# A change to a kernel

A Trainium2 kernel in Tile. Each change is traced through the code before it is run; then its result is given, and at the end why.

## The inputs

The reference program's inputs, by name, type and shape:

~~~text
x: float32 [2, 2048, 512]
ctx_1024: float32 [2, 128, 512]
mask_BxSxS2_ik1: int32 [2, 2048, 128]
L0_xattn_Wq: float32 [512, 1024]
L0_xattn_bq: float32 [1024]
L0_xattn_Wk: float32 [512, 1024]
L0_xattn_bk: float32 [1024]
L0_xattn_Wv: float32 [512, 1024]
L0_xattn_bv: float32 [1024]
L0_xattn_Wo: float32 [1024, 512]
L0_xattn_bo: float32 [512]
L0_xattn_gamma: float32 [512]
L0_xattn_beta: float32 [512]
L1_xattn_Wq: float32 [512, 512]
L1_xattn_Wk: float32 [512, 512]
L1_xattn_Wv: float32 [512, 512]
L1_xattn_Wo: float32 [512, 512]
L1_xattn_bo: float32 [512]
L1_xattn_ln_gamma: float32 [512]
L1_xattn_ln_beta: float32 [512]
~~~

## The kernel

This version passes the check below.

~~~python
import math
from contextlib import ExitStack
import concourse.bass as bass
import concourse.tile as tile
from concourse import mybir
from concourse.masks import make_identity
from concourse._compat import with_exitstack
F32 = mybir.dt.float32
AF = mybir.ActivationFunctionType
ALU = mybir.AluOpType
AX = mybir.AxisListType
PSUM = bass.MemoryType.PSUM
DRAM = bass.MemoryType.DRAM
P = 128
TB = 512
NQ = TB // P
EPS_LN = 1e-5
EPS_SM = 1e-15
LAG = 2
@with_exitstack
def two_cross_attentions(
    ctx: ExitStack,
    tc: tile.TileContext,
    x: bass.AP,
    xT: bass.AP,
    cT: bass.AP,
    maskT: bass.AP,
    wq0: bass.AP,
    bq0: bass.AP,
    wk0: bass.AP,
    bk0: bass.AP,
    wv0: bass.AP,
    bv0: bass.AP,
    wo0: bass.AP,
    bo0: bass.AP,
    g0: bass.AP,
    b0: bass.AP,
    g0c: bass.AP,
    b0c: bass.AP,
    wq1: bass.AP,
    wk1: bass.AP,
    wv1: bass.AP,
    wo1: bass.AP,
    bo1: bass.AP,
    g1: bass.AP,
    b1: bass.AP,
    out: bass.AP,
):
    nc = tc.nc
    B, S, D = x.shape
    K = maskT.shape[1]
    E = wq0.shape[1]
    H = 16
    DK = E // H
    HD = D // H
    assert K == P and DK == 64 and HD == 32
    ND = D // P
    NE = E // P
    NG = H // 4
    SPB = S // TB
    NB = B * SPB
    scaling = 1.0 / math.sqrt(HD)
    def where(t):
        return t // SPB, (t % SPB) * TB
    E_ = mybir.EngineType
    ctx.enter_context(
        tc.manual_schedule(engines={E_.PE, E_.Activation, E_.DVE, E_.Pool, E_.SP})
    )
    const = ctx.enter_context(tc.tile_pool(name="const", bufs=1))
    xs = ctx.enter_context(tc.tile_pool(name="xs", bufs=2))
    dram = ctx.enter_context(tc.tile_pool(name="dram", bufs=1, space=DRAM))
    p_sc = ctx.enter_context(tc.tile_pool(name="p_sc", bufs=1, space=PSUM))
    p_mm = ctx.enter_context(tc.tile_pool(name="p_mm", bufs=2, space=PSUM))
    p_av = ctx.enter_context(tc.tile_pool(name="p_av", bufs=2, space=PSUM))
    def sc_tiles(name, shape):
        return [p_sc.tile([P, *shape], F32, tag=f"sc{n}", name=f"{name}_{n}") for n in range(2)]
    def mm_tile(name):
        return p_mm.tile([P, TB], F32, tag="mm", name=name)
    def av_tile(name):
        return p_av.tile([P, TB], F32, tag="av", name=name)
    ident = const.tile([P, P], F32, tag="ident", name="ident")
    make_identity(nc, ident)
    mhalf = const.tile([P, 1], F32, tag="mhalf", name="mhalf")
    nc.vector.memset(mhalf, -0.5)
    ones = const.tile([P, 32], F32, tag="ones", name="ones")
    nc.vector.memset(ones, 1.0)
    idle = mm_tile("idle")
    for _ in range(6):
        nc.tensor.matmul(idle[:, :P], ident, ident, start=True, stop=True)
    one_row = const.tile([4, P], F32, tag="one_row", name="one_row")
    nc.vector.memset(one_row, 1.0)
    sel = const.tile([P, NG, K], F32, tag="sel", name="sel")
    for g in range(NG):
        for r in range(4):
            rows = slice(32 * r, 32 * (r + 1))
            nc.vector.tensor_scalar(
                sel[rows, g, :], ident[rows, 32 * r + g : 32 * r + g + 1].to_broadcast([32, K]),
                -1.0, None, ALU.mult,
            )
    rel = const.tile([P, 1], F32, tag="rel", name="rel")
    ncs = const.tile([P, NB * NE], F32, tag="ncs", name="ncs")
    k1 = const.tile([P, NG, B * K], F32, tag="k1", name="k1")
    v1 = const.tile([P, B, D], F32, tag="v1", name="v1")
    wide = const.tile([P, 2 * ND, TB], F32, tag="wide", name="wq0")
    wq0s = wide.rearrange("p c m -> p (c m)").rearrange("p (c m) -> p c m", c=ND)
    def chunks(w):
        return w.rearrange("(c p) m -> p c m", p=P)
    def columns(pool, v, name, queue=nc.sync):
        sb = pool.tile(list(v.shape), F32, tag=name, name=name)
        queue.dma_start(sb, v)
        return sb
    def row(pool, v, name):
        sb = pool.tile([P, v.shape[1]], F32, tag=name, name=name)
        nc.sync.dma_start(sb, v.partition_broadcast(P).rearrange("p o m -> p (o m)"))
        return sb
    u_dram = {
        (t, g): dram.tile([P, 2 * TB], F32, tag=f"u_{t}_{g}", name=f"u_{t}_{g}")
        for t in range(NB)
        for g in range(NG)
    }
    top_dram = {
        (t, g): dram.tile([P, 2], F32, tag=f"top_{t}_{g}", name=f"top_{t}_{g}")
        for t in range(NB)
        for g in range(NG)
    }
    rows_dram = [dram.tile([2 * NG, 4, TB], F32, tag=f"rows_{t}", name=f"rows_{t}") for t in range(NB)]
    halves = [range(0, NB // 2), range(NB // 2, NB)]
    den_dram = [
        dram.tile([len(h) * H, TB], F32, tag=f"den_{n}", name=f"den_{n}") for n, h in enumerate(halves)
    ]
    r_dram = [
        dram.tile([len(h) * H, TB], F32, tag=f"r_{n}", name=f"r_{n}") for n, h in enumerate(halves)
    ]
    def den_rows(of, t, g):
        r0 = (t % (NB // 2)) * H + 4 * g
        return of[t // (NB // 2)][r0 : r0 + 4, :]
    fours = ctx.enter_context(tc.tile_pool(name="fours", bufs=4))
    big = ctx.enter_context(tc.tile_pool(name="big", bufs=4))
    eight = ctx.enter_context(tc.tile_pool(name="eight", bufs=8))
    four = ctx.enter_context(tc.tile_pool(name="four", bufs=4))
    uTs, rs, zs, ys, open0 = {}, {}, {}, {}, {}
    def fetch_u(t, g):
        u = big.tile([P, 2, TB], F32, tag="big", name=f"uT_{t}_{g}")
        nc.sync.dma_start(u.rearrange("p j q -> p (j q)"), u_dram[t, g])
        uTs[t, g] = u
    def fetch_r(t, g):
        r = four.tile([P, TB], F32, tag="q", name=f"r_{t}_{g}")
        nc.sync.dma_start(r, den_rows(r_dram, t, g).unsqueeze(1).to_broadcast([4, 32, TB]))
        rs[t, g] = r
    def normalise(t, g):
        u, r = uTs[t, g], rs.pop((t, g))
        nc.gpsimd.tensor_tensor(u, u, r.unsqueeze(1).to_broadcast([P, 2, TB]), ALU.mult)
    def load_residual(t, i):
        b, q0 = where(t)
        z = eight.tile([P, D], F32, tag="z", name=f"z_{t}_{i}")
        nc.sync.dma_start(z, x[b, q0 + i * P : q0 + (i + 1) * P, :])
        zs[t, i] = z
    def residual(t, i):
        nc.gpsimd.tensor_tensor(zs[t, i], zs[t, i], bo0s, ALU.add)
    all_sums = {}
    def sums0(n, pool, tag, bufs):
        all_sums[n] = pool.tile([P, TB], F32, tag=tag, bufs=bufs, name=f"sums0_{n}")
        nc.sync.dma_start(all_sums[n][n * P // 2 : (n + 1) * P // 2, :], den_dram[n])
    def reciprocals0(n):
        rows = slice(n * P // 2, (n + 1) * P // 2)
        sums = all_sums[n][rows, :]
        nc.vector.tensor_scalar(sums, sums, rel[rows, :], None, ALU.add)
        nc.vector.reciprocal(sums, sums)
        nc.sync.dma_start(r_dram[n], sums)
    with tc.tile_pool(name="w1", bufs=1) as w1, tc.tile_pool(name="a2", bufs=2) as a2, tc.tile_pool(
        name="a3", bufs=3
    ) as a3, tc.tile_pool(name="a4", bufs=4) as a4:
        cTs = w1.tile([P, ND, B * K], F32, tag="cT", name="cT")
        first = w1.tile([P, 2 * ND, TB], F32, tag="first", name="wk0")
        wk0s = first.rearrange("p c m -> p (c m)").rearrange("p (c m) -> p c m", c=ND)
        W = 2 * P
        for c in (slice(0, 2), slice(2, 4)):
            nc.scalar.dma_start(cTs[:, c, :], chunks(cT)[:, c, :])
            nc.sync.dma_start(wk0s[:, c, :P], chunks(wk0)[:, c, :P])
        nc.sync.dma_start(wk0s[:, :, P : 2 * P], chunks(wk0)[:, :, P : 2 * P])
        nc.sync.dma_start(wk0s[:, :, 2 * P : 4 * P], chunks(wk0)[:, :, 2 * P : 4 * P])
        bk0s = columns(w1, bk0, "bk0", nc.scalar)
        bq0s = columns(w1, bq0, "bq0", nc.scalar)
        def load_x(t):
            b, q0 = where(t)
            xt = xs.tile([P, ND, TB], F32, tag="xt", name=f"xt_{t}")
            nc.sync.dma_start(xt, xT[b, :, q0 : q0 + TB].rearrange("(c p) q -> p c q", p=P))
            return xt
        def load_mask(t):
            b, q0 = where(t)
            m = a4.tile([P, TB], F32, tag="mask", name=f"mask_{t}")
            nc.gpsimd.dma_start(m, maskT[b, :, q0 : q0 + TB])
            return m
        masks = {0: load_mask(0)}
        xts = {0: load_x(0)}
        wv0s = []
        for n in range(E // W):
            at = slice(n * W, (n + 1) * W)
            if n == 2:
                for c in range(ND):
                    w = big.tile([P, 2, TB], F32, tag="big", name=f"wv0_{c}")
                    wv0s.append(w.rearrange("p n q -> p (n q)"))
                    nc.sync.dma_start(wv0s[c], wv0[c * P : (c + 1) * P, :])
                bv0s = row(w1, bv0, "bv0")
            if n > 1:
                nc.sync.dma_start(wk0s[:, :, at], chunks(wk0)[:, :, at])
            nc.sync.dma_start(wq0s[:, :, at], chunks(wq0)[:, :, at])
        k0 = w1.tile([P, NE, B * K], F32, tag="k0", name="k0")
        v0 = w1.tile([P, B, E], F32, tag="v0", name="v0")
        def keys0(e):
            ps = mm_tile(f"psk0_{e}")
            for c in range(ND):
                nc.tensor.matmul(
                    ps[:, : B * K], wk0s[:, c, e * P : (e + 1) * P], cTs[:, c, :],
                    start=(c == 0), stop=(c == ND - 1),
                )
            nc.scalar.activation(
                k0[:, e, :], ps[:, : B * K], AF.Identity, bias=bk0s[:, e : e + 1]
            )
        def values0(b, n):
            ps = mm_tile(f"psv0_{b}_{n}")
            at = slice(n * TB, (n + 1) * TB)
            for c in range(ND):
                nc.tensor.matmul(
                    ps, cTs[:, c, b * K : (b + 1) * K], wv0s[c][:, at],
                    start=(c == 0), stop=(c == ND - 1),
                )
            nc.vector.tensor_tensor(v0[:, b, at], ps, bv0s[:, at], ALU.add)
        def queries0(t, e):
            ps = mm_tile(f"psq0_{t}_{e}")
            for c in range(ND):
                nc.tensor.matmul(
                    ps, wq0s[:, c, e * P : (e + 1) * P], xts[t][:, c, :],
                    start=(c == 0), stop=(c == ND - 1),
                )
            q = four.tile([P, TB], F32, tag="q", name=f"q0_{t}_{e}")
            nc.scalar.activation(q, ps, AF.Identity, bias=bq0s[:, e : e + 1])
            return q
        tops0, probs0 = {}, {}
        last4 = w1.tile([P, 4], F32, tag="last4", name="last4")
        order = [(t, g) for t in range(NB) for g in range(NG)]
        def scores0(t, g, qs):
            b, _ = where(t)
            st = sc_tiles(f"st_{t}_{g}", [2, TB])
            for n, q in enumerate(qs):
                for j in range(2):
                    rows = slice(j * DK, (j + 1) * DK)
                    nc.tensor.matmul(
                        st[n][:, j, :], k0[rows, 2 * g + n, b * K : (b + 1) * K], q[rows, :],
                        start=True, stop=True,
                    )
            pair = fours.tile([P, 2, 2, TB], F32, tag="p1", name=f"sm_{t}_{g}")
            n0 = 2 * (order.index((t, g)) - len(order) + 2)
            if n0 >= 0:
                top = last4[:, n0 : n0 + 2]
            else:
                top = a2.tile([P, 2], F32, tag="top", name=f"top_{t}_{g}")
            for n in range(2):
                sm = pair[:, n]
                nc.vector.tensor_tensor_reduce(
                    out=sm, in0=st[n], in1=masks[t].unsqueeze(1).to_broadcast([P, 2, TB]),
                    scale=1.0, scalar=-3.4028234e38, op0=ALU.mult, op1=ALU.max,
                    accum_out=top[:, n : n + 1],
                )
                probs0[t, 2 * g + n] = sm
            if n0 >= 0:
                return
            nc.sync.dma_start(top_dram[t, g], top)
            every = a2.tile([P, 2 * P], F32, tag="every", name=f"every_{t}_{g}")
            flat = top_dram[t, g].rearrange("p n -> (p n)").unsqueeze(0)
            nc.sync.dma_start(every, flat.to_broadcast([P, 2 * P]))
            tops0[t, g] = every
        def exponentials0(t, g):
            i = t * NE + 2 * g
            if (t, g) in tops0:
                top = a2.tile([P, 2], F32, tag="whole", name=f"whole_{t}_{g}")
                every = tops0.pop((t, g)).rearrange("p (q n) -> p n q", n=2)
                nc.vector.tensor_reduce(top, every, AX.X, ALU.max)
                nc.vector.tensor_scalar_mul(ncs[:, i : i + 2], top, -1.0)
            for n in range(2):
                s = probs0[t, 2 * g + n]
                nc.scalar.activation(s, s, AF.Exp, bias=ncs[:, i + n : i + n + 1])
                nc.gpsimd.tensor_tensor(
                    s, s, masks[t].unsqueeze(1).to_broadcast([P, 2, TB]), ALU.mult
                )
        def attend0(t, g):
            b, _ = where(t)
            p = [probs0[t, 2 * g + j // 2][:, j % 2, :] for j in range(4)]
            ps = av_tile(f"den0_{t}_{g}")
            for j in range(4):
                nc.tensor.matmul(ps[32 * j : 32 * (j + 1), :], ones, p[j], start=True, stop=True)
            den = a4.tile([P, TB], F32, tag="den", name=f"dens0_{t}_{g}")
            nc.scalar.copy(den, ps)
            u = a3.tile([P, 2, TB], F32, tag="u", name=f"u0_{t}_{g}")
            for half in range(2):
                ps = av_tile(f"psu0_{t}_{g}_{half}")
                for j in range(4):
                    d = (4 * g + j) * DK + half * 32
                    nc.tensor.matmul(
                        ps[32 * j : 32 * (j + 1), :], v0[:, b, d : d + 32], p[j],
                        start=True, stop=True,
                    )
                nc.scalar.copy(u[:, half, :], ps)
            nc.sync.dma_start(
                den_rows(den_dram, t, g), den.rearrange("(j n) q -> j n q", n=32)[:, 0, :]
            )
            nc.sync.dma_start(u_dram[t, g], u.rearrange("p j q -> p (j q)"))
        bo0s, g0s, b0s = row(const, bo0, "bo0"), row(const, g0, "g0"), row(const, b0, "b0")
        bo1s, g1s, b1s = row(w1, bo1, "bo1"), row(const, g1, "g1"), row(const, b1, "b1")
        b0cs = columns(const, b0c, "b0c")
        g0cs = columns(const, g0c, "g0c")
        wo0s = []
        def load_wo0(n):
            w = xs.tile([P, ND, TB], F32, tag="xt", name=f"wo0_{n}")
            nc.sync.dma_start(w, chunks(wo0)[:, n * ND : (n + 1) * ND, :])
            return w
        for j, (t, g) in enumerate(order):
            if g == 0 and t + 1 < NB:
                xts[t + 1] = load_x(t + 1)
                masks[t + 1] = load_mask(t + 1)
            if t == 0 and g != 1:
                for e in range(4) if g == 0 else (2 * g, 2 * g + 1):
                    keys0(e)
            if j in (1, 9):
                for n in range(E // TB):
                    values0(j // 9, n)
            if j == 4:
                w = w1.tile([P, 2 * ND, TB], F32, tag="first", name="wkv1")
                wk1s, wv1s = w[:, :ND, :], w[:, ND:, :]
                nc.sync.dma_start(wk1s, chunks(wk1))
                nc.sync.dma_start(wv1s, chunks(wv1))
            if j == 24:
                sums0(0, w1, "sums0", 1)
            if 24 < j < 29:
                fetch_u(0, j - 25)
            if j == 29:
                wo0s.append(load_wo0(0))
            if j == 5:
                nc.gpsimd.tensor_tensor(b0s, b0s, bo1s, ALU.add)
            qs = [queries0(t, 2 * g), queries0(t, 2 * g + 1)]
            if LAG <= j < len(order) - LAG:
                attend0(*order[j - LAG])
            if 1 <= j < len(order) - 1:
                exponentials0(*order[j - 1])
            scores0(t, g, qs)
        wq1s, wo1s = wide[:, :ND, :], wide[:, ND:, :]
        wo0s.append(load_wo0(1))
        def values1(b):
            ps = mm_tile(f"psv1_{b}")
            for c in range(ND):
                nc.tensor.matmul(
                    ps, cTs[:, c, b * K : (b + 1) * K], wv1s[:, c, :],
                    start=(c == 0), stop=(c == ND - 1),
                )
            nc.scalar.copy(v1[:, b, :], ps)
        def keys1(g):
            ps = mm_tile(f"psk1_{g}")
            for c in range(ND):
                nc.tensor.matmul(
                    ps[:, : B * K], wk1s[:, c, g * P : (g + 1) * P], cTs[:, c, :],
                    start=(c == 0), stop=(c == ND - 1),
                )
            nc.scalar.copy(k1[:, g, :], ps[:, : B * K])
        two_ncs = w1.tile([P, NB * NE, 2], F32, tag="two_ncs", name="two_ncs")
        nM = w1.tile([P, 1], F32, tag="nM", name="nM")
        for i in range(NQ):
            load_residual(0, i)
        attend0(*order[-4])
        residual(0, 0)
        tr = av_tile("trtop")
        nc.tensor.transpose(tr[:4, :P], last4, ident)
        last = w1.tile([4, 1], F32, tag="last", name="last")
        nc.vector.tensor_reduce(last, tr[:4, :P], AX.X, ALU.max)
        diag = w1.tile([4, 4], F32, tag="diag", name="diag")
        nc.vector.tensor_scalar(diag, ident[:4, :4], last, -1.0, ALU.mult, ALU.mult)
        keys1(0)
        ps = av_tile("whole")
        nc.tensor.matmul(ps[:, :4], one_row, diag, start=True, stop=True)
        nc.vector.tensor_copy(ncs[:, NB * NE - 4 :], ps[:, :4])
        nc.vector.tensor_copy(two_ncs, ncs.unsqueeze(2).to_broadcast([P, NB * NE, 2]))
        nc.vector.tensor_reduce(nM, ncs, AX.X, ALU.min)
        exponentials0(*order[-2])
        keys1(1)
        trc = av_tile("trc")
        nc.tensor.transpose(trc[:, :P], two_ncs.rearrange("p i j -> p (i j)"), ident)
        nc.vector.tensor_scalar(rel, trc[:, 0:1], nM, 80.0, ALU.subtract, ALU.min)
        nc.scalar.activation(rel, rel, AF.Exp)
        nc.vector.tensor_scalar_mul(rel, rel, EPS_SM)
        attend0(*order[-3])
        exponentials0(*order[-1])
        reciprocals0(0)
        for g in range(NG):
            fetch_r(0, g)
            normalise(0, g)
        keys1(2)
        keys1(3)
        nc.sync.dma_start(wq1s, chunks(wq1))
        residual(0, 1)
        values1(0)
        attend0(*order[-2])
        values1(1)
        attend0(*order[-1])
        residual(0, 2)
        residual(0, 3)
    two = ctx.enter_context(tc.tile_pool(name="two", bufs=2))
    three = ctx.enter_context(tc.tile_pool(name="three", bufs=3))
    one = ctx.enter_context(tc.tile_pool(name="one", bufs=1))
    late = ctx.enter_context(tc.tile_pool(name="late", bufs=12))
    small = ctx.enter_context(tc.tile_pool(name="small", bufs=8))
    def statistics(z, name, scaled=True):
        bn = small.tile([P, 6], F32, tag="bn", name=f"bn{name}")
        nc.vector.bn_stats(bn, z)
        mv = small.tile([P, 2], F32, tag="mv", name=f"mv{name}")
        nc.vector.bn_aggr(mv, bn)
        rstd = small.tile([P, 1], F32, tag="rstd", name=f"rstd{name}")
        nc.vector.tensor_scalar_add(rstd, mv[:, 1:2], EPS_LN)
        nc.gpsimd.tensor_tensor(rstd, rstd, mhalf, ALU.pow)
        if not scaled:
            return rstd, mv[:, 0:1]
        shift = small.tile([P, 1], F32, tag="shift", name=f"shift{name}")
        nc.vector.tensor_scalar_mul(shift, mv[:, 0:1], -1.0)
        nc.gpsimd.tensor_tensor(shift, shift, rstd, ALU.mult)
        return rstd, shift
    def project0(t, i, half):
        if half == 0:
            open0[t, i] = (av_tile if t == 0 and i < 2 else mm_tile)(f"pso0_{t}_{i}")
        ps = open0[t, i]
        for n in range(4 * half, 4 * half + 4):
            nc.tensor.matmul(
                ps, uTs[t, n // 2][:, n % 2, i * P : (i + 1) * P], wo0s[half][:, n % 4, :],
                start=(n == 0), stop=(n == NE - 1),
            )
    def rest0(t, i):
        z = zs[t, i]
        nc.vector.tensor_tensor(z, open0.pop((t, i)), z, ALU.add)
    def moments0(t, i):
        z = zs[t, i]
        zs[t, i] = z, statistics(z, f"0_{t}_{i}")
    def norm0(t, i):
        z, (rstd, shift) = zs[t, i]
        nc.scalar.activation(z, z, AF.Identity, bias=shift, scale=rstd)
        y = late.tile([P, D], F32, tag="y", name=f"y_{t}_{i}")
        nc.gpsimd.tensor_tensor(y, z, g0s, ALU.mult)
        nc.gpsimd.tensor_tensor(y, y, b0s, ALU.add)
        zs[t, i], ys[t, i] = z, y
    yTs, q1s = {}, {}
    def turn(t, half=None):
        if half in (None, 0):
            yTs[t] = one.tile([P, ND, TB], F32, tag="yT", name=f"yT_{t}")
        rows = range(NQ) if half is None else range(2 * half, 2 * half + 2)
        at = slice(rows[0] * P, (rows[-1] + 1) * P)
        for c in range(ND):
            tr = (mm_tile if c % 2 else av_tile)(f"tr_{t}_{c}_{half}")
            for i in rows:
                z = zs[t, i]
                nc.tensor.transpose(tr[:, i * P : (i + 1) * P], z[:, c * P : (c + 1) * P], ident)
            if (half == 1 and c % 2) or (half is None and c == ND - 1):
                nc.vector.tensor_scalar(
                    yTs[t][:, c, at], tr[:, at], g0cs[:, c : c + 1], b0cs[:, c : c + 1],
                    ALU.mult, ALU.add,
                )
            else:
                nc.scalar.activation(
                    yTs[t][:, c, at], tr[:, at], AF.Identity,
                    bias=b0cs[:, c : c + 1], scale=g0cs[:, c : c + 1],
                )
    def queries1(t, g, half=None):
        if g == 0 and half in (None, 0):
            q1s[t] = two.tile([P, NG, TB], F32, tag="q1", name=f"q1_{t}")
        at = slice(0, TB) if half is None else slice(half * TB // 2, (half + 1) * TB // 2)
        ps = mm_tile(f"psq1_{t}_{g}_{half}")
        for c in range(ND):
            nc.tensor.matmul(
                ps[:, at], wq1s[:, c, g * P : (g + 1) * P], yTs[t][:, c, at],
                start=(c == 0), stop=(c == ND - 1),
            )
        nc.scalar.copy(q1s[t][:, g, at], ps[:, at])
    def maxima(t, g):
        b, _ = where(t)
        ps = sc_tiles(f"mx_{t}_{g}", [2, NQ, K])
        for i in range(NQ):
            for r in range(4):
                rows = slice(32 * r, 32 * (r + 1))
                nc.tensor.matmul(
                    ps[r // 2][:, r % 2, i, :], q1s[t][rows, g, i * P : (i + 1) * P],
                    k1[rows, g, b * K : (b + 1) * K], start=True, stop=True,
                )
        to = tops[t % 2].rearrange("p i (r n) -> p r i n", n=32)[:, :, :, g : g + 1]
        to = to.rearrange("p r i o -> p r (i o)")
        nc.vector.tensor_reduce(to[:, 2:], ps[1], AX.X, ALU.max)
        if t == NB - 1:
            nc.vector.tensor_reduce(to[:, :2], ps[0], AX.X, ALU.max)
            return
        e = fours.tile([P, 4, NQ, K], F32, tag="p1", name=f"e_{t}_{g}")
        less = three.tile([P, 2, NQ], F32, tag="less", name=f"less_{t}_{g}")
        nc.vector.tensor_scalar_mul(less, to[:, 2:, :], -scaling)
        for r in range(2, 4):
            for i in range(NQ):
                nc.scalar.activation(
                    e[:, r, i, :], ps[1][:, r - 2, i, :], AF.Exp, bias=less[:, r - 2, i : i + 1],
                    scale=scaling,
                )
        nc.vector.tensor_reduce(to[:, :2], ps[0], AX.X, ALU.max)
        nc.vector.tensor_tensor(
            e[:, :2], ps[0], to[:, :2, :].unsqueeze(3).to_broadcast([P, 2, NQ, K]), ALU.subtract
        )
        nc.scalar.activation(e[:, :2], e[:, :2], AF.Exp, scale=scaling)
        open_x[t, g] = e
    def sums1(t, g):
        to = sums[t % 2].rearrange("p i r n -> p r i n")[:, :, :, g : g + 1]
        nc.vector.tensor_reduce(
            to.rearrange("p r i o -> p r (i o)"), open_x.pop((t, g)), AX.X, ALU.add
        )
    tTs, probs1, open_x = {}, {}, {}
    def shares1(t):
        share = tops[t % 2].rearrange("p i (r n) -> p i r n", n=32)[:, :, :, NG : 2 * NG]
        nc.vector.reciprocal(share, sums[t % 2])
    def turn_maxima(t):
        tr = av_tile(f"trm_{t}")
        for i in range(NQ):
            nc.tensor.transpose(tr[:, i * P : (i + 1) * P], tops[t % 2][:, i, :], ident)
        tT = two.tile([P, TB], F32, tag="tT", name=f"tT_{t}")
        nc.vector.tensor_copy(tT, tr)
        tTs[t] = tT
        if t == NB - 1:
            return
        for r in range(4):
            nc.sync.dma_start(rows_dram[t][:, r, :], tT[32 * r : 32 * r + 2 * NG, :])
        for g in range(NG):
            p1 = fours.tile([P, 2, 2, TB], F32, tag="p1", name=f"p1_{t}_{g}").rearrange("p a b q -> p (a b) q")
            nc.sync.dma_start(p1, rows_dram[t][g].unsqueeze(0).to_broadcast([P, 4, TB]))
            probs1[t, g] = p1
        for g in range(NG):
            fetch_r1(t, g)
    def fetch_r1(t, g):
        r = three.tile([P, TB], F32, tag="r1", bufs=4, name=f"r1_{t}_{g}")
        nc.sync.dma_start(r, rows_dram[t][NG + g].unsqueeze(1).to_broadcast([4, 32, TB]))
        dens1[t, g] = r
    ctxs, dens1 = {}, {}
    def scores1(t, g):
        b, _ = where(t)
        last = t == NB - 1
        ps = sc_tiles(f"s1_{t}_{g}", [2, TB])
        for r in range(4):
            rows = slice(32 * r, 32 * (r + 1))
            nc.tensor.matmul(
                ps[r // 2][:, r % 2, :], k1[rows, g, b * K : (b + 1) * K], q1s[t][rows, g, :],
                start=True, stop=not last,
            )
        if last:
            for r in range(4):
                rows = slice(32 * r, 32 * (r + 1))
                nc.tensor.matmul(
                    ps[r // 2][:, r % 2, :], sel[rows, g, :], tTs[t][rows, :], start=False, stop=True
                )
            p1 = fours.tile([P, 2, 2, TB], F32, tag="p1", name=f"p1_{t}_{g}")
            p1 = p1.rearrange("p a b q -> p (a b) q")
        else:
            p1 = probs1[t, g]
        for n in range(2):
            at = slice(2 * n, 2 * n + 2)
            if last:
                nc.scalar.activation(p1[:, at], ps[n], AF.Exp, scale=scaling)
            else:
                nc.vector.tensor_tensor(p1[:, at], ps[n], p1[:, at], ALU.subtract)
        probs1[t, g] = p1
    def exponentials1(t, g):
        p1 = probs1[t, g]
        nc.scalar.activation(p1, p1, AF.Exp, scale=scaling)
    def attend1(t, g):
        b, _ = where(t)
        p1 = probs1.pop((t, g))
        if g == 0:
            ctxs[t] = two.tile([P, NG, TB], F32, tag="ctx", name=f"ctx_{t}")
        if t == NB - 1:
            ps = av_tile(f"den1_{t}_{g}")
            for r in range(4):
                nc.tensor.matmul(
                    ps[32 * r : 32 * (r + 1), :], ones, p1[:, r, :], start=True, stop=True
                )
            den = three.tile([P, TB], F32, tag="r1", bufs=4, name=f"dens1_{t}_{g}")
            nc.scalar.copy(den, ps)
            dens1[t, g] = den
        ps = av_tile(f"u1_{t}_{g}")
        for r in range(4):
            h = 4 * g + r
            nc.tensor.matmul(
                ps[32 * r : 32 * (r + 1), :], v1[:, b, h * HD : (h + 1) * HD], p1[:, r, :],
                start=True, stop=True,
            )
        if t == NB - 1:
            nc.scalar.copy(ctxs[t][:, g, :], ps)
            return
        nc.vector.tensor_tensor(ctxs[t][:, g, :], ps, dens1.pop((t, g)), ALU.mult)
    def divide1(t, g):
        den = dens1.pop((t, g))
        nc.vector.reciprocal(den, den)
        nc.vector.tensor_tensor(ctxs[t][:, g, :], ctxs[t][:, g, :], den, ALU.mult)
    open1 = {}
    def project1(t, i, part=None):
        if part != 1:
            open1[t, i] = (av_tile if part == 0 and i > 1 else mm_tile)(f"pso1_{t}_{i}")
        ps = open1[t, i]
        gs = range(NG) if part is None else range(2 * part, 2 * part + 2)
        for g in gs:
            nc.tensor.matmul(
                ps, ctxs[t][:, g, i * P : (i + 1) * P], wo1s[:, g, :],
                start=(g == 0), stop=(g == NG - 1),
            )
    def rest1(t, i):
        y = ys[t, i]
        nc.vector.tensor_tensor(y, open1.pop((t, i)), y, ALU.add)
    def moments1(t, i, scaled=True):
        y = ys[t, i]
        ys[t, i] = y, statistics(y, f"1_{t}_{i}", scaled)
    def whiten1(t, i):
        y, (rstd, shift) = ys[t, i]
        nc.scalar.activation(y, y, AF.Identity, bias=shift, scale=rstd)
    def gamma1(t, i):
        nc.gpsimd.tensor_tensor(ys[t, i][0], ys[t, i][0], g1s, ALU.mult)
    def beta1(t, i):
        nc.gpsimd.tensor_tensor(ys[t, i][0], ys[t, i][0], b1s, ALU.add)
    def norm1(t, i):
        whiten1(t, i)
        gamma1(t, i)
        beta1(t, i)
    def norm1_vector(t, i):
        y, (rstd, mean) = ys[t, i]
        nc.vector.scalar_tensor_tensor(
            out=y, in0=y, scalar=mean, in1=g1s, op0=ALU.subtract, op1=ALU.mult
        )
        nc.vector.scalar_tensor_tensor(out=y, in0=y, scalar=rstd, in1=b1s, op0=ALU.mult, op1=ALU.add)
    def store(t, i):
        b, q0 = where(t)
        nc.sync.dma_start(out[b, q0 + i * P : q0 + (i + 1) * P, :], ys.pop((t, i))[0])
    X, M, S, V, E, Y, O, W = maxima, turn_maxima, scores1, attend1, project1, rest1, norm1, store
    U, G, F, A, D0, J, K0, I = (
        sums1, shares1, load_residual, fetch_r, reciprocals0, rest0, moments0, moments1
    )
    C, P1, L, N, R, Pr, Z, T, Q = divide1, exponentials1, fetch_u, normalise, residual, project0, norm0, turn, queries1
    def steps(t):
        n, f, l = t + 1, t + 2, t - 1
        if n == NB:
            return [
                (X, t, 0), (V, l, 3), (E, l - 1, 2), (Y, l - 1, 2), (I, l - 1, 2), (X, t, 1), (E, l - 1, 3),
                (Y, l - 1, 3), (I, l - 1, 3), (O, l - 1, 2), (X, t, 2), (E, l, 0), (Y, l, 0), (I, l, 0),
                (O, l - 1, 3), (W, l - 1, 2), (X, t, 3), (E, l, 1), (M, t), (Y, l, 1), (I, l, 1), (O, l, 0),
                (W, l - 1, 3), (E, l, 2), (Y, l, 2), (I, l, 2), (O, l, 1), (W, l, 0), (S, t, 0), (E, l, 3),
                (Y, l, 3), (I, l, 3), (O, l, 2), (W, l, 1), (S, t, 1), (V, t, 0), (C, t, 0), (O, l, 3),
                (W, l, 2), (S, t, 2), (V, t, 1), (C, t, 1), (S, t, 3), (V, t, 2), (C, t, 2), (W, l, 3),
                (V, t, 3), (C, t, 3),
            ]
        loads = [(F, f, 0), (F, f, 1), (F, f, 2), (F, f, 3), (A, f, 0), (A, f, 1), (A, f, 2), (A, f, 3)]
        fetches = [(L, f, 0), (L, f, 1), (L, f, 2), (L, f, 3)]
        if t == -1:
            return [
                (Pr, n, 0, 0), *loads, (Pr, n, 1, 0), (Pr, n, 2, 0), (Pr, n, 3, 0), *fetches[:2],
                (Pr, n, 0, 1), (J, n, 0), (K0, n, 0), (R, f, 0), (R, f, 1), (Pr, n, 1, 1), (J, n, 1), (K0, n, 1),
                (Z, n, 0), (Pr, n, 2, 1), (J, n, 2), (K0, n, 2), (Z, n, 1), (N, f, 0), (Pr, n, 3, 1), (J, n, 3),
                (K0, n, 3), *fetches[2:], (T, n, 0), (Z, n, 2), (N, f, 1), (Q, n, 0, 0), (Z, n, 3),
                (Q, n, 1, 0), (Q, n, 2, 0), (Q, n, 3, 0), (T, n, 1), (D0, 1), (N, f, 2), (N, f, 3),
                (Q, n, 0, 1), (Q, n, 1, 1), (Q, n, 2, 1), (Q, n, 3, 1), (X, n, 0), (Pr, f, 0, 0),
                (Pr, f, 0, 1), (U, n, 0), (R, f, 2), (R, f, 3),
            ]
        if t == 0:
            return [
                (X, t, 1), (J, n, 0), (K0, n, 0), *loads, (Pr, n, 1, 0), (Z, n, 0), (Pr, n, 1, 1), (U, t, 1),
                (X, t, 2), (J, n, 1), (K0, n, 1), (Pr, n, 2, 0), (Z, n, 1), (Pr, n, 2, 1), (U, t, 2), (X, t, 3),
                (J, n, 2), (Pr, n, 3, 0), (Pr, n, 3, 1), (J, n, 3), *fetches, (U, t, 3), (G, t),
                (K0, n, 2), (K0, n, 3), (T, n, 0), (Z, n, 2), (Q, n, 0, 0), (M, t), (Z, n, 3), (Q, n, 1, 0),
                (Q, n, 2, 0), (Q, n, 3, 0), (T, n, 1), (N, f, 0), (Q, n, 0, 1), (Q, n, 1, 1), (S, t, 0),
                (P1, t, 0), (N, f, 1), (R, f, 0), (Q, n, 2, 1), (S, t, 1), (P1, t, 1), (V, t, 0), (N, f, 2),
                (Pr, f, 0, 0), (S, t, 2), (P1, t, 2), (V, t, 1), (N, f, 3), (Pr, f, 0, 1), (S, t, 3),
                (P1, t, 3), (V, t, 2), (Q, n, 3, 1), (R, f, 1), (R, f, 2),
            ]
        start = [
            (X, t, 0), (J, n, 0), (K0, n, 0), *loads, *([(V, l, 3)] if t == 1 else []), (Pr, n, 1, 0), (Z, n, 0),
            *([(R, n, 2)] if t > 1 else []), (Pr, n, 1, 1), (U, t, 0), (X, t, 1), (J, n, 1), (K0, n, 1),
            (Pr, n, 2, 0), (Z, n, 1), (R, n, 3), (Pr, n, 2, 1), (U, t, 1), (X, t, 2), (J, n, 2), (K0, n, 2),
            (Pr, n, 3, 0), (Z, n, 2), (Pr, n, 3, 1), (U, t, 2), (J, n, 3), *fetches, (X, t, 3), (K0, n, 3),
            (E, l, 0), (Y, l, 0), (U, t, 3), (G, t), (Z, n, 3), (E, l, 1), (Y, l, 1), (I, l, 0), (I, l, 1),
        ]
        if n == NB - 1:
            return start + [
                (T, n), (M, t), (O, l, 0), (Q, n, 0), (O, l, 1), (Q, n, 1), (S, t, 0), (P1, t, 0),
                (Q, n, 2), (S, t, 1), (P1, t, 1), (V, t, 0), (W, l, 0), (Q, n, 3), (S, t, 2), (P1, t, 2),
                (V, t, 1), (W, l, 1), (S, t, 3), (P1, t, 3), (V, t, 2),
            ]
        return start + [
            (N, f, 0), (E, l, 2), (O, l, 0), (M, t), (Y, l, 2), (I, l, 2), (N, f, 1), (E, l, 3), (Y, l, 3),
            (T, n), (I, l, 3), (O, l, 1), (Q, n, 0), (O, l, 2), (N, f, 2), (S, t, 0), (P1, t, 0), (Q, n, 1),
            (N, f, 3), (S, t, 1), (P1, t, 1), (V, t, 0), (O, l, 3), (R, f, 0), (W, l, 0), (Q, n, 2), (S, t, 2),
            (P1, t, 2), (V, t, 1), (W, l, 1), (Q, n, 3), (S, t, 3), (P1, t, 3), (V, t, 2), (W, l, 2),
            (Pr, f, 0, 0), (V, t, 3), (W, l, 3), (Pr, f, 0, 1), (R, f, 1),
        ]
    def go(steps):
        for step, of, *rest in steps:
            if 0 <= of < NB:
                step(of, *rest)
    tops = [one.tile([P, NQ, P], F32, tag=f"tops{n}", name=f"tops{n}") for n in range(2)]
    for n in range(2):
        nc.gpsimd.memset(tops[n], 0.0)
    sums = [one.tile([P, NQ, 4, NG], F32, tag=f"sums{n}", name=f"sums{n}") for n in range(2)]
    sums0(1, three, "r1", 4)
    for t in range(-1, NB):
        go(steps(t))
        if t == -1:
            nc.sync.dma_start(wo1s, chunks(wo1))
    t = NB - 1
    for i in range(NQ):
        project1(t, i, 0)
    for i in range(NQ):
        project1(t, i, 1)
        if i == 1:
            whiten1(t, 0)
            gamma1(t, 0)
        rest1(t, i)
        moments1(t, i, i == 0)
    beta1(t, 0)
    for i in (0, 3, 1, 2):
        if i:
            norm1_vector(t, i)
        store(t, i)
def kernel(**inputs):
    import numpy as np
    import concourse.bacc as bacc
    from concourse.bass_utils import run_bass_kernel_spmd
    a = {k: np.asarray(v) for k, v in inputs.items()}
    x, cx, mask = a["x"], a["ctx_1024"], a["mask_BxSxS2_ik1"]
    def columns(v):
        return v.reshape(-1, P).T
    wo0 = a["L0_xattn_Wo"]
    laid = {
        "x": x,
        "xT": x.transpose(0, 2, 1),
        "cT": cx.reshape(-1, cx.shape[-1]).T,
        "maskT": mask.transpose(0, 2, 1),
        "wq0": a["L0_xattn_Wq"],
        "bq0": columns(a["L0_xattn_bq"]),
        "wk0": a["L0_xattn_Wk"],
        "bk0": columns(a["L0_xattn_bk"]),
        "wv0": a["L0_xattn_Wv"],
        "bv0": a["L0_xattn_bv"][None],
        "wo0": wo0.reshape(4, 4, 2, 32, -1).transpose(0, 2, 1, 3, 4).reshape(wo0.shape),
        "bo0": a["L0_xattn_bo"][None],
        "g0": a["L0_xattn_gamma"][None],
        "b0": a["L0_xattn_beta"][None],
        "g0c": columns(a["L0_xattn_gamma"]),
        "b0c": columns(a["L0_xattn_beta"]),
        "wq1": a["L1_xattn_Wq"].T,
        "wk1": a["L1_xattn_Wk"].T,
        "wv1": a["L1_xattn_Wv"].T,
        "wo1": a["L1_xattn_Wo"].T,
        "bo1": a["L1_xattn_bo"][None],
        "g1": a["L1_xattn_ln_gamma"][None],
        "b1": a["L1_xattn_ln_beta"][None],
    }
    nc = bacc.Bacc("TRN2", target_bir_lowering=False, num_devices=1)
    arrays, args = {}, []
    for name, v in laid.items():
        v = np.ascontiguousarray(v)
        arrays[f"in_{name}_dram"] = v
        args.append(
            nc.dram_tensor(f"in_{name}_dram", v.shape, mybir.dt.from_np(v.dtype), kind="ExternalInput").ap()
        )
    res = nc.dram_tensor("out_0_dram", x.shape, F32, kind="ExternalOutput").ap()
    with tile.TileContext(nc) as tc:
        two_cross_attentions(tc, *args, res)
    r = run_bass_kernel_spmd(nc, [arrays], core_ids=[0])
    return r.results[0]["out_0_dram"]
~~~

## The check

Each version is built for the chip and then run in the instruction-level simulator with its race detector on. The run must end, and the outputs must be finite and agree with the reference within bounds. A version can fail by a data race, a semaphore race, a deadlock, NaN or inf, wrong values, a read of memory that it has not written, or a refusal by the build. The simulator fills memory that was never written with NaN and refuses most reads of bytes that still belong to an earlier tile. Tile gives a tile its slot at its first write; tiles of one tag take their slots in the order in which the code first writes them, while other ready work may be reordered; a deadlock over slots is found when the kernel is built.

## Change 1, to the kernel above

~~~diff
--- before.py
+++ after.py
@@ -16,7 +16,6 @@
 NQ = TB // P
 EPS_LN = 1e-5
 EPS_SM = 1e-15
-LAG = 2
 @with_exitstack
 def two_cross_attentions(
     ctx: ExitStack,
@@ -67,7 +66,7 @@
         tc.manual_schedule(engines={E_.PE, E_.Activation, E_.DVE, E_.Pool, E_.SP})
     )
     const = ctx.enter_context(tc.tile_pool(name="const", bufs=1))
-    xs = ctx.enter_context(tc.tile_pool(name="xs", bufs=2))
+    xs = ctx.enter_context(tc.tile_pool(name="xs", bufs=4))
     dram = ctx.enter_context(tc.tile_pool(name="dram", bufs=1, space=DRAM))
     p_sc = ctx.enter_context(tc.tile_pool(name="p_sc", bufs=1, space=PSUM))
     p_mm = ctx.enter_context(tc.tile_pool(name="p_mm", bufs=2, space=PSUM))
@@ -109,8 +108,8 @@
         sb = pool.tile(list(v.shape), F32, tag=name, name=name)
         queue.dma_start(sb, v)
         return sb
-    def row(pool, v, name):
-        sb = pool.tile([P, v.shape[1]], F32, tag=name, name=name)
+    def row(pool, v, name, tag=None):
+        sb = pool.tile([P, v.shape[1]], F32, tag=tag or name, name=name)
         nc.sync.dma_start(sb, v.partition_broadcast(P).rearrange("p o m -> p (o m)"))
         return sb
     u_dram = {
@@ -183,28 +182,35 @@
         bq0s = columns(w1, bq0, "bq0", nc.scalar)
         def load_x(t):
             b, q0 = where(t)
-            xt = xs.tile([P, ND, TB], F32, tag="xt", name=f"xt_{t}")
-            nc.sync.dma_start(xt, xT[b, :, q0 : q0 + TB].rearrange("(c p) q -> p c q", p=P))
-            return xt
+            pool, tag = (big, "big") if t // 2 % 2 else (xs, "xt")
+            tiles = []
+            for h in range(2):
+                xt = pool.tile([P, 2, TB], F32, tag=tag, name=f"xt_{t}_{h}")
+                rows = xT[b, 2 * h * P : 2 * (h + 1) * P, q0 : q0 + TB]
+                nc.sync.dma_start(xt, rows.rearrange("(c p) q -> p c q", p=P))
+                tiles.append(xt)
+            xts[t] = tiles
         def load_mask(t):
             b, q0 = where(t)
             m = a4.tile([P, TB], F32, tag="mask", name=f"mask_{t}")
             nc.gpsimd.dma_start(m, maskT[b, :, q0 : q0 + TB])
             return m
-        masks = {0: load_mask(0)}
-        xts = {0: load_x(0)}
+        xts = {}
+        masks = {0: load_mask(0), 1: load_mask(1)}
+        load_x(0)
         wv0s = []
         for n in range(E // W):
             at = slice(n * W, (n + 1) * W)
-            if n == 2:
+            if n == 1:
+                load_x(1)
                 for c in range(ND):
                     w = big.tile([P, 2, TB], F32, tag="big", name=f"wv0_{c}")
                     wv0s.append(w.rearrange("p n q -> p (n q)"))
                     nc.sync.dma_start(wv0s[c], wv0[c * P : (c + 1) * P, :])
-                bv0s = row(w1, bv0, "bv0")
+                bv0s = [row(eight, bv0[:, n * TB : (n + 1) * TB], f"bv0_{n}", "z") for n in range(E // TB)]
+            nc.sync.dma_start(wq0s[:, :, at], chunks(wq0)[:, :, at])
             if n > 1:
                 nc.sync.dma_start(wk0s[:, :, at], chunks(wk0)[:, :, at])
-            nc.sync.dma_start(wq0s[:, :, at], chunks(wq0)[:, :, at])
         k0 = w1.tile([P, NE, B * K], F32, tag="k0", name="k0")
         v0 = w1.tile([P, B, E], F32, tag="v0", name="v0")
         def keys0(e):
@@ -225,24 +231,99 @@
                     ps, cTs[:, c, b * K : (b + 1) * K], wv0s[c][:, at],
                     start=(c == 0), stop=(c == ND - 1),
                 )
-            nc.vector.tensor_tensor(v0[:, b, at], ps, bv0s[:, at], ALU.add)
+            nc.vector.tensor_tensor(v0[:, b, at], ps, bv0s[n], ALU.add)
+        s1 = w1.tile([P, NG, 2, P], F32, tag="s1", name="s1")
+        s2 = w1.tile([P, NG, 2, P], F32, tag="s2", name="s2")
+        s4 = w1.tile([P, NG, 2, P], F32, tag="s4", name="s4")
+        db0 = w1.tile([P, NE], F32, tag="db0", name="db0")
+        def halves0(g):
+            return [
+                [wq0s[:, 2 * k : 2 * k + 2, (2 * g + m) * P : (2 * g + m + 1) * P] for k in range(2)]
+                for m in range(2)
+            ]
+        def weight_sums(g):
+            (a11, a12), (a21, a22) = halves0(g)
+            nc.vector.tensor_tensor(s1[:, g], a21, a22, ALU.add)
+            nc.vector.tensor_tensor(a21, a11, a21, ALU.subtract)
+            nc.vector.tensor_tensor(s2[:, g], s1[:, g], a11, ALU.subtract)
+            nc.vector.tensor_tensor(s4[:, g], a12, s2[:, g], ALU.subtract)
+        token_sums = {}
+        def sums_tile(p, n, c):
+            return eight.tile([P, TB], F32, tag="z", name=f"t{n}_{p}_{c}")
+        def token_sums_1(p):
+            (b11, _), (b12, b22) = xts[2 * p], xts[2 * p + 1]
+            for c in range(2):
+                t1, t2 = sums_tile(p, 1, c), sums_tile(p, 2, c)
+                nc.vector.tensor_tensor(t1, b12[:, c], b11[:, c], ALU.subtract)
+                nc.vector.tensor_tensor(t2, b22[:, c], t1, ALU.subtract)
+                token_sums[p, c] = t1, t2
+        def token_sums_2(p):
+            (_, b21), (b12, b22) = xts[2 * p], xts[2 * p + 1]
+            for c in range(2):
+                t1, t2 = token_sums[p, c]
+                nc.vector.tensor_tensor(b12[:, c], b22[:, c], b12[:, c], ALU.subtract)
+                t4 = sums_tile(p, 4, c)
+                nc.vector.tensor_tensor(t4, b21[:, c], t2, ALU.subtract)
+                token_sums[p, c] = t1, t2, t4
+        queries = {}
         def queries0(t, e):
             ps = mm_tile(f"psq0_{t}_{e}")
             for c in range(ND):
                 nc.tensor.matmul(
-                    ps, wq0s[:, c, e * P : (e + 1) * P], xts[t][:, c, :],
+                    ps, wq0s[:, c, e * P : (e + 1) * P], xts[t][c // 2][:, c % 2, :],
                     start=(c == 0), stop=(c == ND - 1),
                 )
             q = four.tile([P, TB], F32, tag="q", name=f"q0_{t}_{e}")
             nc.scalar.activation(q, ps, AF.Identity, bias=bq0s[:, e : e + 1])
-            return q
+            queries[t, e] = q
+        def queries_pair(p, g, between):
+            a, b = 2 * p, 2 * p + 1
+            e0, e1 = 2 * g, 2 * g + 1
+            (a11, a12), (a21, a22) = halves0(g)
+            (b11, b21), (b12, b22) = xts[a], xts[b]
+            t1, t2, t4 = zip(*(token_sums[p, c] for c in range(2)))
+            def product(n, w, x, tile_of):
+                ps = tile_of(f"ps{n}_{p}_{g}")
+                for c in range(2):
+                    nc.tensor.matmul(
+                        ps, w[:, c, :], x[c] if isinstance(x, tuple) else x[:, c, :],
+                        start=(c == 0), stop=(c == 1),
+                    )
+                return ps
+            def q_tile(t, e):
+                queries[t, e] = four.tile([P, TB], F32, tag="q", name=f"q0_{t}_{e}")
+                return queries[t, e]
+            def add(out, ps, sb, bias=None):
+                if bias is None:
+                    nc.vector.tensor_tensor(out, ps, sb, ALU.add)
+                else:
+                    nc.vector.scalar_tensor_tensor(
+                        out=out, in0=ps, scalar=bias, in1=sb, op0=ALU.add, op1=ALU.add
+                    )
+            less1 = db0[:, e0 : e0 + 1]
+            c11 = q_tile(a, e0)
+            ps = product(1, a11, b11, mm_tile)
+            nc.scalar.activation(c11, ps, AF.Identity, bias=bq0s[:, e1 : e1 + 1])
+            c12 = q_tile(b, e0)
+            add(c12, product(6, s2[:, g], t2, mm_tile), c11)
+            c21 = q_tile(a, e1)
+            add(c21, product(7, a21, b12, av_tile), c12)
+            add(c11, product(2, a12, b21, av_tile), c11, less1)
+            between()
+            c22 = q_tile(b, e1)
+            ps = product(5, s1[:, g], t1, mm_tile)
+            add(c22, ps, c21)
+            add(c12, ps, c12, less1)
+            add(c21, product(4, a22, t4, mm_tile), c21)
+            add(c12, product(3, s4[:, g], b22, av_tile), c12)
         tops0, probs0 = {}, {}
         last4 = w1.tile([P, 4], F32, tag="last4", name="last4")
-        order = [(t, g) for t in range(NB) for g in range(NG)]
-        def scores0(t, g, qs):
+        order = [(2 * p + n, g) for p in range(NB // 2) for g in range(NG) for n in range(2)]
+        def scores0(t, g):
             b, _ = where(t)
             st = sc_tiles(f"st_{t}_{g}", [2, TB])
-            for n, q in enumerate(qs):
+            for n in range(2):
+                q = queries.pop((t, 2 * g + n))
                 for j in range(2):
                     rows = slice(j * DK, (j + 1) * DK)
                     nc.tensor.matmul(
@@ -306,45 +387,76 @@
             )
             nc.sync.dma_start(u_dram[t, g], u.rearrange("p j q -> p (j q)"))
         bo0s, g0s, b0s = row(const, bo0, "bo0"), row(const, g0, "g0"), row(const, b0, "b0")
-        bo1s, g1s, b1s = row(w1, bo1, "bo1"), row(const, g1, "g1"), row(const, b1, "b1")
+        g1s, b1s = row(const, g1, "g1"), row(const, b1, "b1")
         b0cs = columns(const, b0c, "b0c")
         g0cs = columns(const, g0c, "g0c")
         wo0s = []
-        def load_wo0(n):
-            w = xs.tile([P, ND, TB], F32, tag="xt", name=f"wo0_{n}")
-            nc.sync.dma_start(w, chunks(wo0)[:, n * ND : (n + 1) * ND, :])
-            return w
-        for j, (t, g) in enumerate(order):
-            if g == 0 and t + 1 < NB:
-                xts[t + 1] = load_x(t + 1)
-                masks[t + 1] = load_mask(t + 1)
-            if t == 0 and g != 1:
+        def load_wo0():
+            for n in range(NE // 2):
+                w = xs.tile([P, 2, TB], F32, tag="xt", name=f"wo0_{n}")
+                nc.sync.dma_start(w, chunks(wo0)[:, 2 * n : 2 * n + 2, :])
+                wo0s.append(w)
+        nc.vector.tensor_tensor(db0[:, :-1], bq0s[:, :-1], bq0s[:, 1:], ALU.subtract)
+        for i in range(len(order) // 2):
+            p, g = i // NG, i % NG
+            steps0 = order[2 * i : 2 * i + 2]
+            if g == (2 if p == 0 else 1) and p + 1 < NB // 2:
+                for t in (2 * p + 2, 2 * p + 3):
+                    load_x(t)
+                    masks[t] = load_mask(t)
+            if p == 0 and g != 1:
                 for e in range(4) if g == 0 else (2 * g, 2 * g + 1):
                     keys0(e)
-            if j in (1, 9):
+            if i == 1:
                 for n in range(E // TB):
-                    values0(j // 9, n)
-            if j == 4:
+                    values0(1, n)
+            if i == 4:
                 w = w1.tile([P, 2 * ND, TB], F32, tag="first", name="wkv1")
                 wk1s, wv1s = w[:, :ND, :], w[:, ND:, :]
                 nc.sync.dma_start(wk1s, chunks(wk1))
                 nc.sync.dma_start(wv1s, chunks(wv1))
-            if j == 24:
+                bo1s = row(four, bo1, "bo1", "q")
+                nc.gpsimd.tensor_tensor(b0s, b0s, bo1s, ALU.add)
+            if i == 12:
                 sums0(0, w1, "sums0", 1)
-            if 24 < j < 29:
-                fetch_u(0, j - 25)
-            if j == 29:
-                wo0s.append(load_wo0(0))
-            if j == 5:
-                nc.gpsimd.tensor_tensor(b0s, b0s, bo1s, ALU.add)
-            qs = [queries0(t, 2 * g), queries0(t, 2 * g + 1)]
-            if LAG <= j < len(order) - LAG:
-                attend0(*order[j - LAG])
-            if 1 <= j < len(order) - 1:
-                exponentials0(*order[j - 1])
-            scores0(t, g, qs)
+            if i == 13:
+                load_wo0()
+            def earlier(i=i):
+                exponentials0(*order[2 * i - 1])
+            if i == 0:
+                queries0(0, 0)
+                queries0(0, 1)
+            else:
+                queries_pair(p, g, earlier)
+            if i == len(order) // 2 - 1:
+                for n in range(NG):
+                    fetch_u(0, n)
+            scores0(*steps0[0])
+            if i == 0:
+                queries0(1, 0)
+                queries0(1, 1)
+                weight_sums(1)
+            else:
+                attend0(*order[2 * i - 2])
+            if i == 0:
+                token_sums_1(0)
+            elif g == NG - 1 and p + 1 < NB // 2:
+                token_sums_1(p + 1)
+            scores0(*steps0[1])
+            if i == 0:
+                for n in range(E // TB):
+                    values0(0, n)
+                token_sums_2(0)
+                weight_sums(2)
+            elif i < len(order) // 2 - 1:
+                attend0(*order[2 * i - 1])
+            if i < len(order) // 2 - 1:
+                exponentials0(*steps0[0])
+            if g == NG - 1 and p + 1 < NB // 2:
+                token_sums_2(p + 1)
+            if i in (1, 2):
+                weight_sums((3, 0)[i - 1])
         wq1s, wo1s = wide[:, :ND, :], wide[:, ND:, :]
-        wo0s.append(load_wo0(1))
         def values1(b):
             ps = mm_tile(f"psv1_{b}")
             for c in range(ND):
@@ -365,7 +477,7 @@
         nM = w1.tile([P, 1], F32, tag="nM", name="nM")
         for i in range(NQ):
             load_residual(0, i)
-        attend0(*order[-4])
+        attend0(*order[-3])
         residual(0, 0)
         tr = av_tile("trtop")
         nc.tensor.transpose(tr[:4, :P], last4, ident)
@@ -386,13 +498,12 @@
         nc.vector.tensor_scalar(rel, trc[:, 0:1], nM, 80.0, ALU.subtract, ALU.min)
         nc.scalar.activation(rel, rel, AF.Exp)
         nc.vector.tensor_scalar_mul(rel, rel, EPS_SM)
-        attend0(*order[-3])
+        keys1(2)
         exponentials0(*order[-1])
         reciprocals0(0)
         for g in range(NG):
             fetch_r(0, g)
             normalise(0, g)
-        keys1(2)
         keys1(3)
         nc.sync.dma_start(wq1s, chunks(wq1))
         residual(0, 1)
@@ -427,7 +538,7 @@
         ps = open0[t, i]
         for n in range(4 * half, 4 * half + 4):
             nc.tensor.matmul(
-                ps, uTs[t, n // 2][:, n % 2, i * P : (i + 1) * P], wo0s[half][:, n % 4, :],
+                ps, uTs[t, n // 2][:, n % 2, i * P : (i + 1) * P], wo0s[n // 2][:, n % 2, :],
                 start=(n == 0), stop=(n == NE - 1),
             )
     def rest0(t, i):
~~~

### Trace

1. The hunks in order:
 - `LAG` goes.
 - `xs` has 4 slots instead of 2, each now half the size.
 - `row` takes a `tag`.
 - `load_x` makes two `[P, 2, TB]` tiles, from `xs` or, for odd pairs, from `big`. Masks 0 and 1 load at once, and `bv0` moves into two `eight`/"z" tiles.
 - New `w1` tiles `s1`, `s2`, `s4` and `db0`; new functions `weight_sums`, `token_sums_1`, `token_sums_2` and `queries_pair`.
 - `order` becomes `[(2 * p + n, g) for p ... for g ... for n in range(2)]`.
 - The main loop is rewritten over 16 pairs. `bo1` uses tag "q", and `wo0` is four `xt` tiles.
 - After the loop, `attend0(*order[-4])` becomes `order[-3]`, and `keys1(2)` moves.
 - `project0` indexes `wo0s[n // 2][:, n % 2]`.

2. Sizes. H = 16 and DK = 64 give E = 1024, so NE = 8. D = 512 gives ND = 4, and H = 16 gives NG = 4. The transpose of `two_ncs` into `trc[:, :P]` needs NB * NE * 2 = 128, so NB = 8. There are 32 entries in `order` and 16 pairs.

3. Does the first phase still fit? In bytes per partition:
 - `const` 38400, `xs` 16384, `fours` 32768, `big` 16384, `eight` 16384, `four` 8192: 128512.
 - `w1`: cT 4096, first 16384, k0 8192, v0 8192, three sums 12288, sums0 2048, two_ncs 512, small ones about 224: 51936.
 - `a2` 2176, `a3` 12288, `a4` 16384.
 - Total 211296. The Trainium skill's SBUF page gives about 208 KiB usable. It fits by about 1.5 KiB.

4. Is the seven-product algebra right? `weight_sums` gives S1 = A21+A22, A21 := A11-A21 = S3, S2 = S1-A11 and S4 = A12-S2. The token sums give T1 = B12-B11, T2 = B22-T1, B12 := B22-B12 = T3 and T4' = B21-T2 (the negative of Winograd's T4). Then c11 = P1+P2, c12 = P1+P6+P5+P3, c22 = P1+P6+P7+P5, and c21 = P1+P6+P7 plus A22·T4', which restores the sign. This matches.

5. Bias: `c11` starts with bq[e1], and c12 and c21 inherit it. `less1` = bq[e0]-bq[e1] is added once to c11 and once to c12. c21 and c22 keep bq[e1]. `db0[:, :-1]` covers columns 0..6 and the reads use 0, 2, 4, 6. Closed.

6. Do the in-place updates come before their products and after the plain reads? Pair 0 uses plain `queries0` for g = 0, before `token_sums_2(0)` rewrites xts[1][0]. `weight_sums(1)` and `(2)` run in i = 0, `(3)` in i = 1 and `(0)` in i = 2. Their first products are at i = 1, 2, 3 and 4. All are in time.

7. Slots of "xt" and "big". xts[0] and xts[1] fill the four `xs` slots. wv0 takes the four `big` slots and is last read by `values0(1, n)` at i = 1, while t = 2, 3 load at i = 2. t = 4, 5 load at i = 5, after pair 0 ends at i = 3. t = 6, 7 load at i = 9, after pair 1 ends at i = 7. `load_wo0` at i = 13 follows i = 11. `fetch_u` at i = 15 is placed after the last `queries_pair`. Every release precedes its waiter in program order.

8. Slots of "z": bv0 2, t1/t2 4 and t4 2 make exactly 8. `token_sums_1(1)` at i = 3 follows `queries_pair(0, 3)` and can use the bv0 and old sum slots. The residuals come after pair 3. No cycle.

9. Tag "q": at i = 4 `bo1s` takes one slot and `c11`, `c12`, `c21` take the other three. `c22` waits for the GpSimd add that reads `bo1s`. That add precedes `between` and needs only an SP DMA whose slot is freed by i = 3's scores. No cycle.

10. PSUM in a pair: P1 and P6 use "mm", P7 and P2 use "av". P5 needs P1 read by ScalarE, P4 needs P6 read by VectorE, and P3 needs P7 read. VectorE reads P6, P7 and P2 in that order before the `between` work. Each add has only one PSUM tensor input. Closed.

11. "p1" has four slots. At `scores0(order[2i+1])` the live tiles are 2i-1, 2i and 2i+1, since `attend0(order[2i-2])` comes before it. `every` has two slots: 2i-1 is consumed in `between`, before `scores0(order[2i])`. Closed.

12. Does every entry get attended and exponentiated? In i = 15, `between` runs exp 29, `attend0(order[28])` runs, and exp 30 is skipped. Afterwards attend 29, exp 30, exp 31, attend 30 and attend 31 follow. Complete.

13. Who writes `ncs`, now that `order` differs? `exponentials0` writes `ncs[:, i : i + 2]` with `i = t * NE + 2 * g`, but only if `(t, g) in tops0`. `scores0` returns early when `n0 >= 0`, that is for indices 30 and 31, so those two have no `tops0`.

14. Under the old order indices 30 and 31 were (7, 2) and (7, 3): columns 60, 61 and 62, 63. The tail line `nc.vector.tensor_copy(ncs[:, NB * NE - 4 :], ps[:, :4])` filled exactly 60..63. It lies between the hunks that touch the tail and is unchanged.

15. Under the new order index 30 is (6, 3), with i = 6·8 + 6 = 54, and index 31 is (7, 3), with i = 62. The tail copy still writes 60..63. Columns 54 and 55 therefore have no writer: the only other writer is `exponentials0` for (6, 3), which skips it. Columns 60 and 61, already set for (7, 2) at index 29, are overwritten by the maxima of (6, 3).

16. Who reads 54 and 55? `nc.vector.tensor_copy(two_ncs, ncs.unsqueeze(2)...)` reads all 64 columns, and so does `tensor_reduce(nM, ncs, AX.X, ALU.min)`. `exponentials0(*order[-2])` then uses `ncs[:, 54:55]` and `ncs[:, 55:56]` as Exp biases. `ncs` is in `const`, opened first with one slot, so those bytes belong to no earlier tile. They hold the NaN fill.

17. Does the NaN spread? ScalarE computes func(scale * in + bias), and by the Trainium skill's account of `exp` a NaN gives NaN. The probabilities of (6, 3) become NaN, as do `den0` and `u0` for it. The transpose of `two_ncs` carries columns 54 and 55 of `ncs` into `trc` and thus `rel`. Independently, the context of t = 6 feeds the projection and the output. No schedule avoids it.

18. Remaining places: `project0` with `wo0s[n // 2][:, n % 2]` matches the four two-chunk tiles for n = 0..7. `sums0(0)` at i = 12 needs t = 0..3, whose last attend is index 15 at i = 8. Both hold.

19. Weighing: space, slots and algebra hold. The certain fault is the unmoved tail copy, which leaves columns 54 and 55 of `ncs` unwritten. The bytes are fresh rather than another tile's, so the forecast is NaN on the way, first at the copy to `two_ncs` and the Exp of (6, 3). A report as an unwritten read is the nearest alternative; the overwritten columns 60 and 61 rank lower.

Verdict before the run: it produces NaN or inf (chance of passing: 3 in 100).

### Result

The version read memory that it had not written, or went out of bounds.

~~~text
RuntimeError: Attempt to read data for sbuf tensor ncs_110 (id: 12) accessed memory that's partially uninitialized
~~~

## Trying a fix

Step 15 found this: `ncs` in the message is the tile whose columns 54 and 55, for entry (6, 3), have no writer. The repair must send both pairs of maxima to the columns that `order` gives; the tail copy alone fixes 60..63, which also spares 60 and 61.

~~~diff
--- before.py
+++ after.py
@@ -489,5 +489,7 @@
         ps = av_tile("whole")
         nc.tensor.matmul(ps[:, :4], one_row, diag, start=True, stop=True)
-        nc.vector.tensor_copy(ncs[:, NB * NE - 4 :], ps[:, :4])
+        for n, (t, g) in enumerate(order[-2:]):
+            i = t * NE + 2 * g
+            nc.vector.tensor_copy(ncs[:, i : i + 2], ps[:, 2 * n : 2 * n + 2])
         nc.vector.tensor_copy(two_ncs, ncs.unsqueeze(2).to_broadcast([P, NB * NE, 2]))
         nc.vector.tensor_reduce(nM, ncs, AX.X, ALU.min)
~~~

`last4` holds (6, 3) in columns 0 and 1 and (7, 3) in 2 and 3, so the copies fill 54, 55 and 62, 63, and all 64 columns of `ncs` are written before `two_ncs` reads them. Only one small VectorE copy is added, with no new tile or slot. What remains is a fault later in the run that the stop at `ncs` hid; the trace gives no sign of one. Chance of passing: 90 in 100.

The patched version passed the check.

The run confirms that the pair copies of `ncs` end the refused read and that the outputs agree; the patched version was not run on a chip. The patch cures the fault: each pair of maxima goes to its own entry's columns, and (7, 2) keeps 60 and 61. It gives up no part of change 1, and its second copy is the only added instruction. It is the repair, not the old tail copy, that spares 60 and 61; the old copy overwrote them.

## Why change 1 failed

The rule is that every byte a VectorE instruction reads must have been written; the message shows the checker applying it, and `two_ncs` and `nM` both take the whole tile. Before the change the old `order` protected these lines: its last two entries had adjacent columns, so one slice served both. The code would be wrong on a chip too: unset bytes would become Exp biases for (6, 3) and enter `nM` (not run).

The trace in hindsight. The cause was found, but the outcome was missed: step 19 says "the forecast is NaN on the way", whereas the run stopped on the read of partially uninitialized bytes, which the trace ranked only as "the nearest alternative". Steps 13 to 16 decide the case and hold.

Step 17's spread of NaN was not run, since the read is refused first.

To carry over. When a change reorders a loop, recompute every index that a later line hardcodes for particular iterations, here the final four columns of `ncs`. In this check, a VectorE read that takes in bytes no instruction wrote, here a whole-tile read of `ncs`, is refused at the read, before any NaN spreads.
